# A change to a kernel

A Trainium2 kernel in raw Bass. Each change is traced through the code before it is run; then its result is given, and at the end why.

## The inputs

The reference program's inputs, by name, type and shape:

~~~text
x: float32 [8, 112, 256]
ctx_1024: float32 [8, 375, 256]
L0_attn_W_qk: float32 [256, 256]
L0_attn_W_v: float32 [256, 256]
L0_attn_alibi_slope: float32 [1]
L0_xattn_Wk: float32 [256, 256]
L0_xattn_Wv: float32 [256, 256]
L0_xattn_bv: float32 [256]
L0_xattn_Wq: float32 [256, 256]
L0_xattn_bq: float32 [256]
L0_xattn_Wo: float32 [256, 256]
L0_xattn_bo: float32 [256]
L0_ffn_gate_w: float32 [8, 256]
L0_ffn_gate_b: float32 [8]
L0_ffn_expert_bias: float32 [8]
L0_ffn_w1: float32 [8, 256, 1024]
L0_ffn_b1: float32 [8, 1024]
L0_ffn_w2: float32 [8, 1024, 256]
L0_ffn_b2: float32 [8, 256]
~~~

## The kernel

This version passes the check below. Parts that the changes do not touch are left out, as marked.

~~~python
from contextlib import ExitStack
import concourse.bass as bass
from concourse import mybir
F32 = mybir.dt.float32
BF16 = mybir.dt.bfloat16
F16 = mybir.dt.float16
I32 = mybir.dt.int32
U32 = mybir.dt.uint32
ALU = mybir.AluOpType
ACT = mybir.ActivationFunctionType
AX = mybir.AxisListType
P = 128
MASKED = -1.0e30
EPS = 1e-5
DROP = 4096
def decoder_layer(nc, x, ctx_in, w_qk, w_v, slope, wk, w_xv, bv, wq, bq, wo, bo,
                  gate_w, gate_b, expert_bias, w1, b1, w2, b2, out):
    B, S, D = x.shape
    SK = ctx_in.shape[1]
    E, _, F = w1.shape
    DC = D // P
    KC = 3
    SP_ = SK // KC
    FC = F // P
    FH = F // 2
    N = B * S
    TILES = -(-N // P)
    SLOTS = TILES + E - 1
    COLS = SLOTS + 2
    WE = 2 * DC * F
    BR = F + D
    SCALE = float(D) ** -0.5
    assert S <= P and SP_ * KC == SK and SP_ <= P and DC == 2 and FC * D == DC * F
    with ExitStack() as stack:
        def sb(name, shape, dt=F32):
            return stack.enter_context(nc.sbuf_tensor(name, shape, dt))
        def sem(name):
            return stack.enter_context(nc.semaphore(name))
        x2_rows = nc.dram_tensor("x2_rows", [N, D], F32, kind="Internal").ap()
        bias_parts = nc.dram_tensor("bias_parts", [3, E, BR], BF16, kind="Internal").ap()
        w_ex = sb("w_ex", [P, E * WE])
        bias_rows = sb("bias_rows", [P, E * BR], BF16)
        ident = sb("ident", [P, P])
        ones = sb("ones", [P, P])
# ... lines 45 to 49 left out
        wqk_s = sb("wqk_s", [P, DC, D])
        wvT = sb("wvT", [P, DC, D])
        a_x = sb("a_x", [P, DC, D])
        m_x = sb("m_x", [P, DC, D])
        c_x = sb("c_x", [P, DC])
        b_x = sb("b_x", [S, D])
        gwT = sb("gwT", [P, DC, E])
        gb = sb("gb", [S, E])
        shared = sb("shared", [P, 4480])
        raw = shared[:, 0:5 * DC * D].rearrange("p (n c d) -> p n c d", n=5, c=DC)
        raw_wv, raw_wo, raw_wq, raw_wk, raw_xv = (raw[:, n] for n in range(5))
        woT = shared[:, 2560:3072].rearrange("p (c d) -> p c d", c=DC)
        bst = shared[0:E, 3072:3072 + BR]
        gw_raw = sb("gw_raw", [E, D])
        gb_raw = sb("gb_raw", [S, 2, E])
        bq_col = sb("bq_col", [P, DC])
        bv_col = sb("bv_col", [P, DC])
        bv_wide = sb("bv_wide", [P, DC, S])
        bo_row = sb("bo_row", [1, D])
        slope_c = sb("slope_c", [S, 1])
        xw = [sb(f"xw{u}", [S, D]) for u in range(2)]
# ... lines 71 to 73 left out
        y1 = sb("y1", [S, D])
        x1 = sb("x1", [S, D])
        x1b = [sb(f"x1b{u}", [S, D]) for u in range(2)]
        x2 = sb("x2", [S, D])
        x2T = sb("x2T", [P, DC, S])
        cw_own = sb("cw_own", [SP_, KC, D])
        late = [(E - 1) * WE]
        def borrow(rows, *shape):
            n = shape[0] * (shape[1] if len(shape) == 2 else 1)
            v = w_ex[0:rows, late[0]:late[0] + n]
            late[0] += n
            assert late[0] <= E * WE
            return v.rearrange("p (a b) -> p a b", b=shape[1]) if len(shape) == 2 else v
        cw = [cw_own, borrow(SP_, KC, D)]
        xT = borrow(P, DC, S)
        gT = borrow(P, DC, S)
        uT = borrow(P, DC, S)
        x1T = borrow(P, DC, S)
# ... lines 92 to 97 left out
        st = sb("st", [P, 64])
        logit = sb("logit", [S, B, E])
        rt = sb("rt", [S, 2200])
        bpart = rt[0:E, 0:3 * BR // 2].bitcast(BF16).rearrange("p (n f) -> p n f", n=3)
# ... lines 102 to 119 left out
        bank = [stack.enter_context(nc.psum_tensor(f"bank{n}", [P, 512], F32)) for n in range(8)]
        def cols2(b, n=S):
            return bank[b][:, 0:DC * n].rearrange("p (c n) -> p c n", c=DC)
        names = """x_in0 x_in1 ctx_in0 ctx_in1 wqk_in wv_in weights_in small_in experts_in ident_ready ones_ready
            alibi_flat alibi_ready wide_ready tables_ready
            wvT_psum wvT_ready woT_psum woT_ready gwT_psum gwT_ready a_psum a_ready m_psum m_ready c_psum
            c_ready bx_psum bx_ready bias_split bias_stored bias_in bias_zeroed
# ... lines 127 to 133 left out
            hT0_psum hT1_psum hT0_ready hT1_ready y3_psum y3_ready y3_bn y3_agg y3_stats y3_rstd o_ready
            scattered0 scattered1 passed""".split()
        s = {n: sem(n) for n in names}
        x_in = [s["x_in0"], s["x_in1"]]
        c_in = [s["ctx_in0"], s["ctx_in1"]]
        gathered = [s["gathered0"], s["gathered1"]]
        scattered = [s["scattered0"], s["scattered1"]]
        idx_ready = [s["idx_ready0"], s["idx_ready1"]]
        oidx_ready = [s["oidx_ready0"], s["oidx_ready1"]]
        def wait(e, name, n):
            if not (isinstance(n, int) and n <= 0):
                e.wait_ge(s[name], n)
        def waited(e):
            e.sem_inc(s["passed"], 1)
        class Step:
            def __init__(self, t, u):
                self.t, self.u = t, u
                self.n = 2 * t + u
                self.a, self.b, self.c, self.d, self.g = (self.batch(k) for k in range(5))
            def batch(self, k):
                n = self.n - k
                return n if not isinstance(n, int) or 0 <= n < B else None
            def half(self, k):
                side = (self.u - k) % 2
                return side, self.t + (self.u - k - side) // 2
        STAGES = 5
        FULL = -(-(STAGES - 1) // 2)
        def run_steps(e, step, between=None):
            for n in range(2 * FULL):
                if between:
                    between(n)
                step(Step(n // 2, n % 2))
            with e.Fori(FULL, B // 2) as t:
                for u in range(2):
                    step(Step(t, u))
            for n in range(B, B + STAGES - 1):
                step(Step(n // 2, n % 2))
        block = stack.enter_context(nc.Block())
        @block.sync
        def _(sp):
            def load_x(k, step):
                side, before = step.half(k)
                if not (isinstance(before, int) and before == 0):
                    sp.wait_ge(s["y1_ready"], step.n - k - 1)
                sp.dma_start(xw[side][:, :], x[bass.ds(step.n - k, 1), :, :].rearrange("o s d -> (o s) d")).then_inc(x_in[side], 16)
            def load_ctx(k, step):
                side, before = step.half(k)
                if not (isinstance(before, int) and before == 0):
                    sp.wait_ge(s["ccT_psum"], step.n - k - 1)
                sp.dma_start(cw[side].rearrange("p c d -> p (c d)") if side else cw[side][:, :, :].rearrange("p c d -> p (c d)"),
                             ctx_in[bass.ds(step.n - k, 1), :, :].rearrange("o (p c) d -> (o p) (c d)", c=KC)).then_inc(c_in[side], 16)
            def load_weight(dst, src, name):
                sp.dma_start(dst, src.rearrange("(c p) e -> p c e", p=P)).then_inc(s[name], 16)
            def step(p):
                if p.g is not None:
                    sp.wait_ge(s["x2_ready"], p.g + 1)
                    sp.dma_start(x2_rows[bass.ds(p.g * S, S), :], x2[:, :]).then_inc(s["x2_stored"], 16)
                if p.batch(1) is not None and not (isinstance(p.n, int) and p.n < 3):
                    load_ctx(1, p)
                if p.batch(-1) is not None and not (isinstance(p.n, int) and p.n < 1):
                    load_x(-1, p)
            sp.sem_inc(s["x2_stored"], 16)
            load_x(0, Step(0, 0))
            load_weight(wqk_s[:, :, :], w_qk, "wqk_in")
            load_weight(raw_wv, w_v, "wv_in")
            load_x(0, Step(0, 1))
            for dst, src in ((raw_wo, wo), (raw_wq, wq), (raw_wk, wk), (raw_xv, w_xv)):
                load_weight(dst, src, "weights_in")
            load_ctx(0, Step(0, 0))
            load_ctx(0, Step(0, 1))
            for n in range(2 * FULL):
                step(Step(n // 2, n % 2))
            with sp.Fori(FULL, B // 2 - 1) as t:
                for u in range(2):
                    step(Step(t, u))
            for n in range(B - 2, B + STAGES - 1):
                step(Step(n // 2, n % 2))
        @block.gpsimd
        def _(pool):
            pool.memset(ident[:, :], 0.0).then_inc(s["ident_ready"], 1)
            pool.wait_ge(s["ident_ready"], 1)
            pool.affine_select(out=ident[:, :], in_=ident[:, :], compare_op=ALU.not_equal, fill=1.0, base=0,
                               pattern=[[-1, P]], channel_multiplier=1).then_inc(s["ident_ready"], 1)
            def rstd(n, k, rows):
                pool.wait_ge(s[f"y{n}_stats"], k + 1)
                pool.tensor_tensor(st[0:rows, 8 * n + 2:8 * n + 3], st[0:rows, 8 * n + 2:8 * n + 3], st[0:rows, 40:41],
                                   ALU.pow).then_inc(s[f"y{n}_rstd"], 1)
            def add_bias(p):
                side, before = p.half(2)
                pool.wait_ge(s["x1_ready"], p.c + 1)
                if not (isinstance(before, int) and before == 0):
                    pool.wait_ge(s["y2_ready"], p.c - 1)
                pool.wait_ge(s["bx_ready"], 1)
                pool.tensor_tensor(x1b[side][:, :], x1[:, :], b_x[:, :], ALU.add).then_inc(s["x1b_ready"], 1)
            pool.iota(iota_i[:, 0:P], pattern=[[1, P]], base=0, channel_multiplier=-1).then_inc(s["ones_ready"], 1)
            pool.iota(iota_i[:, P:2 * P], pattern=[[1, P]], base=0, channel_multiplier=0).then_inc(s["ones_ready"], 1)
            pool.iota(iota_i[:, 2 * P:2 * P + B], pattern=[[S, B]], base=0, channel_multiplier=1).then_inc(s["ones_ready"], 1)
            pool.memset(st[:, 40:41], -0.5).then_inc(s["ones_ready"], 1)
            pool.memset(ones[:, :], 1.0).then_inc(s["ones_ready"], 1)
            pool.memset(ones3[:, :], 0.0).then_inc(s["ident_ready"], 1)
            pool.memset(ones16[:, :], 1.0).then_inc(s["ones_ready"], 1)
            pool.wait_ge(s["ident_ready"], 3)
            pool.memset(ones3[0:3, :], 1.0).then_inc(s["ones_ready"], 1)
            pool.wait_ge(s["ones_ready"], 7)
            pool.affine_select(out=low16[:, :], in_=ones16[:, :], compare_op=ALU.is_gt, fill=0.0, base=0,
                               pattern=[[1, P]], channel_multiplier=-1).then_inc(s["ones_ready"], 1)
            pool.wait_ge(s["alibi_flat"], 1)
            pool.affine_select(out=alibi[:, :], in_=alibi[:, :], compare_op=ALU.is_ge, fill=MASKED, base=0,
                               pattern=[[-1, S]], channel_multiplier=1).then_inc(s["alibi_ready"], 1)
            pool.memset(bias_rows[:, :].bitcast(F32), 0.0).then_inc(s["bias_zeroed"], 1)
            pool.wait_ge(s["bias_split"], 1)
            pool.dma_start(bias_parts.rearrange("n e f -> e n f"), bpart[:, :, :]).then_inc(s["bias_stored"], 16)
            pool.wait_ge(s["bias_stored"], 16)
            pool.wait_ge(s["bias_zeroed"], 1)
            pool.dma_start(bias_rows[0:3, :], bias_parts.rearrange("n e f -> n (e f)")).then_inc(s["bias_in"], 16)
            def step(p):
                if p.c is not None:
                    rstd(1, p.c, S)
                if p.g is not None:
                    rstd(2, p.g, S)
                if p.c is not None:
                    add_bias(p)
            run_steps(pool, step)
            last_row = pool.to_reg(N - 1)
            def gather(u, k):
                pool.wait_ge(idx_ready[u], k + 1)
                waited(pool)
                pool.indirect_dma_start(xg[u], None, x2_rows, bass.IndirectOffsetOnAxis(ap=idx_in[u][:, :].bitcast(U32), axis=0),
                                        bounds_check=last_row, oob_is_err=False).then_inc(gathered[u], 16)
            def keep(u, k):
                pool.wait_ge(gathered[u], 16 * (k + 1))
                pool.wait_ge(s["y3_ready"], 2 * k + u + 1)
                waited(pool)
                pool.tensor_scalar(x_keep, xg[u], 1.0, 0.0, ALU.mult, ALU.add).then_inc(s["kept"], 1)
                pool.wait_ge(s["xgT_psum"], 2 * k + u + 1)
            pool.wait_ge(s["x2_stored"], 16 * (B + 1))
# ... lines 270 to 273 left out
            with pool.Fori(0, SLOTS // 2) as t:
                for u in range(2):
                    with pool.If(2 * t + u < used):
                        keep(u, t)
                        gather(u, t + 1)
                        pool.wait_ge(s["y3_stats"], 2 * t + u + 1)
                        pool.tensor_tensor(st[:, 26:27], st[:, 26:27], st[:, 40:41], ALU.pow).then_inc(s["y3_rstd"], 1)
                        pool.wait_ge(s["o_ready"], 2 * t + u + 1)
                        pool.wait_ge(oidx_ready[u], t + 1)
# ... lines 283 to 291 left out
        def _(act):
            def load_expert(e):
                act.dma_start(w_ex[:, bass.ds(e * WE, WE // 2)].rearrange("p (c f) -> p c f", c=DC),
                              w1[bass.ds(e, 1), :, :].rearrange("o (c p) f -> p (o c) f", p=P)).then_inc(s["experts_in"], 16)
                act.dma_start(w_ex[:, bass.ds(e * WE + WE // 2, WE // 2)].rearrange("p (c d) -> p c d", c=FC),
                              w2[bass.ds(e, 1), :, :].rearrange("o (c p) d -> p (o c) d", p=P)).then_inc(s["experts_in"], 16)
            def copy(dst, src, scale=1.0):
                return act.activation(dst, src, ACT.Copy, scale=scale)
            def step(p):
                if not isinstance(p.n, int) or 1 <= p.n < B:
                    load_expert(p.n - 1)
                if p.b is not None:
                    act.wait_ge(s["pT_psum"], p.b + 1)
                    copy(pT[:, :], bank[1][0:S, 0:S]).then_inc(s["pT_ready"], 1)
                if p.d is not None:
                    act.wait_ge(s["pcT_psum"], p.d + 1)
                    copy(pcT[:, :, :], bank[2][0:SP_, 0:KC * S].rearrange("p (c n) -> p c n", c=KC)).then_inc(s["pcT_ready"], 1)
                if p.b is not None:
                    act.wait_ge(s["uT_psum"], p.b + 1)
                    copy(uT[:, :, :], cols2(4)).then_inc(s["uT_ready"], 1)
                if p.a is not None:
                    act.wait_ge(s["xT_psum"], p.a + 1)
                    copy(xT[:, :, :], cols2(0)).then_inc(s["xT_ready"], 1)
                if p.d is not None:
                    act.wait_ge(s["ccT_psum"], p.d + 1)
                    copy(ccT[:, :, :], cols2(1)).then_inc(s["ccT_ready"], 1)
                if p.c is not None:
                    act.wait_ge(s["x1T_psum"], p.c + 1)
                    copy(x1T[:, :, :], cols2(3)).then_inc(s["x1T_ready"], 1)
                if p.a is not None:
                    act.wait_ge(s["gT_psum"], p.a + 1)
                    copy(gT[:, :, :], cols2(0), SCALE).then_inc(s["gT_ready"], 1)
                if p.g is not None:
                    act.wait_ge(s["x2T_psum"], p.g + 1)
                    copy(x2T[:, :, :], cols2(7)).then_inc(s["x2T_ready"], 1)
                if p.c is not None:
                    act.wait_ge(s["cT_psum"], p.c + 1)
                    copy(cT[:, 0, :], bank[5][:, 0:SK]).then_inc(s["cT_ready"], 1)
                    act.wait_ge(s["rT_psum"], p.c + 1)
                    act.wait_ge(s["c_ready"], 1)
                    for d in range(DC):
                        act.activation(rT[:, d, :], cols2(2)[:, d, :], ACT.Identity, bias=c_x[:, d:d + 1]).then_inc(s["rT_ready"], 1)
                if p.a is not None:
                    act.wait_ge(s["sc_max"], p.a + 1)
                    act.activation(pr[:, :], sc[:, :], ACT.Exp, bias=st[0:S, 0:1], accum_out=st[0:S, 1:2]).then_inc(s["p_ready"], 1)
                if p.c is not None:
                    act.wait_ge(s["sc2_max"], p.c + 1)
                    act.activation(pc[:, :], bank[5][0:S, 0:SK], ACT.Exp, bias=st[0:S, 2:3], accum_out=st[0:S, 3:4]).then_inc(s["pc_ready"], 1)
            def between(n):
                if n != 1:
                    return
                act.wait_ge(s["wvT_psum"], 1)
                copy(wvT[:, :, :], bank[4][:, :].rearrange("p (c d) -> p c d", c=DC)).then_inc(s["wvT_ready"], 1)
                act.wait_ge(s["woT_psum"], 1)
                copy(woT, bank[5][:, :].rearrange("p (c d) -> p c d", c=DC)).then_inc(s["woT_ready"], 1)
                act.wait_ge(s["a_psum"], 1)
                copy(a_x[:, :, :], bank[6][:, :].rearrange("p (c d) -> p c d", c=DC), SCALE).then_inc(s["a_ready"], 1)
                act.wait_ge(s["gwT_psum"], 1)
                copy(gwT[:, :, :], bank[2][:, 0:DC * E].rearrange("p (c d) -> p c d", c=DC)).then_inc(s["gwT_ready"], 1)
                act.wait_ge(s["m_psum"], 1)
                copy(m_x[:, :, :], bank[7][:, :].rearrange("p (c d) -> p c d", c=DC)).then_inc(s["m_ready"], 1)
                act.wait_ge(s["c_psum"], 1)
                copy(c_x[:, :], bank[5][:, 0:DC], SCALE).then_inc(s["c_ready"], 1)
                act.wait_ge(s["bx_psum"], 1)
                copy(b_x[:, :], bank[6][0:S, 0:D]).then_inc(s["bx_ready"], 1)
            for dst, src in ((gw_raw[:, :], gate_w), (bst[:, 0:F], b1), (bst[:, F:BR], b2),
                             (gb_raw[:, 0, :], gate_b.partition_broadcast(S)),
                             (gb_raw[:, 1, :], expert_bias.partition_broadcast(S)),
                             (slope_c[:, :], slope.partition_broadcast(S)),
                             (bo_row[:, :], bo.rearrange("(o d) -> o d", o=1)),
                             (bq_col[:, :], bq.rearrange("(c p) -> p c", p=P)),
                             (bv_col[:, :], bv.rearrange("(c p) -> p c", p=P))):
                act.dma_start(dst, src, allow_slow_non_contiguous=True).then_inc(s["small_in"], 16)
            run_steps(act, step, between)
            act.wait_ge(s["out2_psum"], B)
            act.wait_ge(s["x2_ready"], B)
            load_expert(E - 1)
            def xg_evacuated(n):
                act.wait_ge(s["xgT_psum"], n + 1)
                copy(xgT, cols2(6, P)).then_inc(s["xgT_ready"], 1)
            xg_evacuated(0)
            act.wait_ge(s["used_ready"], 1)
            used = act.value_load(slots_used[0:1, 0:1], min_val=TILES, max_val=SLOTS)
            with act.Fori(0, SLOTS // 2) as t:
                for u in range(2):
                    n = 2 * t + u
                    with act.If(n < used):
# ... lines 379 to 383 left out
                        act.wait_ge(s["hT1_psum"], n + 1)
                        copy(hidT[:, FC // 2:FC, :], bank[3][:, :].rearrange("p (c n) -> p c n", c=FC // 2)).then_inc(s["hT1_ready"], 1)
        @block.vector
        def _(dve):
            done = [0]
            def link(ins):
                done[0] += 1
                ins.then_inc(s["route"], 1)
                dve.wait_ge(s["route"], done[0])
            dve.wait_ge(s["ones_ready"], 8)
            dve.wait_ge(s["small_in"], 16 * 9)
            dve.tensor_copy(num[:, :], iota_i[0:S, P:2 * P])
            dve.tensor_copy(num16[:, :], iota_i[0:S, P:2 * P])
            link(dve.tensor_copy(sc[:, :], iota_i[0:S, 0:S]))
            dve.tensor_scalar(alibi[:, :], sc[:, :], slope_c[:, 0:1], None, ALU.mult).then_inc(s["alibi_flat"], 1)
            dve.tensor_tensor(gb[:, :], gb_raw[:, 0, :], gb_raw[:, 1, :], ALU.add).then_inc(s["logit_ready"], 1)
            dve.tensor_copy(bv_wide[:, :, :], bv_col[:, :].unsqueeze(2).to_broadcast([P, DC, S])).then_inc(s["wide_ready"], 1)
            def ln_mean(n, y, rows, k):
                part = st[0:rows, 38 + 6 * n:44 + 6 * n]
                dve.wait_ge(s[f"y{n}_ready"], k + 1 + (n == 3))
                dve.bn_stats(part, y).then_inc(s[f"y{n}_bn"], 1)
            def ln_merge(n, rows, k):
                part = st[0:rows, 38 + 6 * n:44 + 6 * n]
                dve.wait_ge(s[f"y{n}_bn"], k + 1)
                waited(dve)
                dve.bn_aggr(st[0:rows, 8 * n + 1:8 * n + 3], part).then_inc(s[f"y{n}_agg"], 1)
            def ln_var(n, rows, k):
                dve.wait_ge(s[f"y{n}_agg"], k + 1)
                dve.tensor_scalar(st[0:rows, 8 * n + 2:8 * n + 3], st[0:rows, 8 * n + 2:8 * n + 3], EPS, None,
                                  ALU.add).then_inc(s[f"y{n}_stats"], 1)
            def ln_apply(n, dst, y, rows, k):
                dve.wait_ge(s[f"y{n}_rstd"], k + 1)
                return dve.tensor_scalar(dst, y, st[0:rows, 8 * n + 1:8 * n + 2], st[0:rows, 8 * n + 2:8 * n + 3],
                                         ALU.subtract, ALU.mult)
            def step(p):
                if p.b is not None:
                    dve.wait_ge(s["p_ready"], p.b + 1)
                    dve.reciprocal(st[0:S, 4:5], st[0:S, 1:2]).then_inc(s["p_inv"], 1)
                if p.d is not None:
                    dve.wait_ge(s["pc_ready"], p.d + 1)
                    dve.reciprocal(st[0:S, 5:6], st[0:S, 3:4]).then_inc(s["pc_inv"], 1)
                if p.c is not None:
                    if not (isinstance(p.c, int) and p.c == 0):
                        dve.wait_ge(s["x1b_ready"], p.c)
                    ln_apply(1, x1[:, :], y1[:, :], S, p.c).then_inc(s["x1_ready"], 1)
                if p.g is not None:
                    dve.wait_ge(s["x2_stored"], 16 * p.g + 16)
                    ln_apply(2, x2[:, :], y2[:, :], S, p.g).then_inc(s["x2_ready"], 1)
                if p.c is not None:
                    dve.wait_ge(s["cT_psum"], p.c + 1)
                    dve.tensor_copy(cT[:, 1, :], bank[6][:, 0:SK]).then_inc(s["cT_ready"], 1)
                if p.a is not None:
                    dve.wait_ge(s["sc_psum"], p.a + 1)
                    dve.wait_ge(s["alibi_ready"], 1)
                    dve.tensor_tensor(sc[:, :], bank[3][0:S, 0:S], alibi[:, :], ALU.add).then_inc(s["sc_biased"], 1)
                    dve.wait_ge(s["sc_biased"], p.a + 1)
                    dve.tensor_reduce(st[0:S, 0:1], sc[:, :], AX.X, ALU.max, negate=True).then_inc(s["sc_max"], 1)
                if p.g is not None:
                    dve.wait_ge(s["gate_psum"], p.g + 1)
                    dve.wait_ge(s["logit_ready"], 1)
                    dve.tensor_tensor(logit[:, bass.ds(p.g, 1), :].rearrange("p o e -> p (o e)"), bank[7][0:S, 0:E],
                                      gb[:, :], ALU.add).then_inc(s["logit_ready"], 1)
                if p.c is not None:
                    dve.wait_ge(s["sc2_psum"], p.c + 1)
                    dve.tensor_reduce(st[0:S, 2:3], bank[5][0:S, 0:SK], AX.X, ALU.max, negate=True).then_inc(s["sc2_max"], 1)
                if p.b is not None:
                    dve.wait_ge(s["out1_psum"], p.b + 1)
                    dve.wait_ge(s["p_inv"], p.b + 1)
                    dve.scalar_tensor_tensor(y1[:, :], bank[4][0:S, 0:D], st[0:S, 4:5], xw[p.half(1)[0]][:, :],
                                             ALU.mult, ALU.add).then_inc(s["y1_ready"], 1)
                    ln_mean(1, y1[:, :], S, p.b)
                if p.d is not None:
                    dve.wait_ge(s["out2_psum"], p.d + 1)
                    dve.wait_ge(s["pc_inv"], p.d + 1)
                    dve.wait_ge(s["x1b_ready"], p.d + 1)
                    dve.scalar_tensor_tensor(y2[:, :], bank[6][0:S, 0:D], st[0:S, 5:6], x1b[p.half(3)[0]][:, :],
                                             ALU.mult, ALU.add).then_inc(s["y2_ready"], 1)
                if p.b is not None:
                    ln_merge(1, S, p.b)
                if p.d is not None:
                    ln_mean(2, y2[:, :], S, p.d)
                if p.b is not None:
                    ln_var(1, S, p.b)
                if p.d is not None:
                    ln_merge(2, S, p.d)
                    ln_var(2, S, p.d)
            def between(n):
                if n != 1:
                    return
                hi, mid, low = (bpart[:, n, :] for n in range(3))
                link(dve.tensor_copy(hi, bst))
                link(dve.tensor_tensor(bst, bst, hi, ALU.subtract))
                link(dve.tensor_copy(mid, bst))
                link(dve.tensor_tensor(bst, bst, mid, ALU.subtract))
                dve.tensor_copy(low, bst).then_inc(s["bias_split"], 1)
            run_steps(dve, step, between)
            at = [0]
            def room(*shape):
                n = 1
                for d in shape:
                    n *= d
                v = rt[:, at[0]:at[0] + n]
                at[0] += n
                if len(shape) == 2:
                    v = v.rearrange("p (a b) -> p a b", b=shape[1])
                if len(shape) == 3:
                    v = v.rearrange("p (a b c) -> p a b c", b=shape[1], c=shape[2])
                return v
            order = [0]
            def do(ins, *after):
                order[0] += 1
                ins.then_inc(s["route2"], 1)
                return order[0]
            def need(n):
                dve.wait_ge(s["route2"], n)
            def rows(v, n):
                return v.unsqueeze(1).to_broadcast([S, n, v.shape[-1]])
            def cols(v, n):
                return v.unsqueeze(2).to_broadcast([S, v.shape[-1], n])
# ... lines 503 to 607 left out
        def _(pe):
            def mm(dst, lhsT, rhs, k, last):
                return pe.matmul(dst, lhsT, rhs, start=(k == 0), stop=(k == last))
            def project(dst, weights, act_T):
                for e in range(DC):
                    for d in range(DC):
                        last = mm(dst[:, e, :], weights[:, d, e * P:(e + 1) * P], act_T[:, d, :], d, DC - 1)
                return last
            def flip(b, src, rows):
                for d in range(DC):
                    last = pe.transpose(cols2(b, rows)[:, d, :], src[:, d * P:(d + 1) * P], ident[0:rows, 0:rows])
                return last
            def flip_weights(b, src):
                dst = bank[b][:, :].rearrange("p (c d) -> p c d", c=DC)
                for d in range(DC):
                    for e in range(DC):
                        last = pe.transpose(dst[:, d, e * P:(e + 1) * P], src[:, e, d * P:(d + 1) * P], ident[:, :])
                return last
            def step(p):
                if p.b is not None:
                    pe.wait_ge(s["p_ready"], p.b + 1)
                    pe.transpose(bank[1][0:S, 0:S], pr[:, :], ident[0:S, 0:S]).then_inc(s["pT_psum"], 1)
                if p.d is not None:
                    pe.wait_ge(s["pc_ready"], p.d + 1)
# ... lines 632 to 634 left out
                if p.b is not None:
                    pe.wait_ge(s["pT_ready"], p.b + 1)
                    if not (isinstance(p.b, int) and p.b == 0):
                        pe.wait_ge(s["y1_ready"], p.b)
                    for d in range(DC):
                        last = mm(cols2(4)[:, d, :], xw[p.half(1)[0]][:, d * P:(d + 1) * P], pT[:, :], 0, 0)
                    last.then_inc(s["uT_psum"], 1)
                if p.a is not None:
                    side, before = p.half(0)
                    pe.wait_ge(x_in[side], 16 * (before + 1))
                    flip(0, xw[side], S).then_inc(s["xT_psum"], 1)
                if p.d is not None:
                    side, _ = p.half(3)
                    pe.wait_ge(s["pcT_ready"], p.d + 1)
# ... lines 649 to 652 left out
                if p.c is not None:
                    pe.wait_ge(s["x1_ready"], p.c + 1)
                    pe.wait_ge(s["sc_biased"], p.c + 2 if p.batch(1) is not None else B)
                    flip(3, x1, S).then_inc(s["x1T_psum"], 1)
                if p.a is not None:
                    pe.wait_ge(s["xT_ready"], p.a + 1)
                    pe.wait_ge(s["wqk_in"], 16)
                    project(cols2(0), wqk_s, xT).then_inc(s["gT_psum"], 1)
                if p.g is not None:
                    pe.wait_ge(s["x2_ready"], p.g + 1)
                    pe.wait_ge(s["logit_ready"], p.g + 1)
                    flip(7, x2, S).then_inc(s["x2T_psum"], 1)
                if p.c is not None:
                    side, before = p.half(2)
# ... lines 667 to 699 left out
                        last = mm(bank[6][0:S, 0:D], ccT[:, d, :], m_x[:, d, :], d, DC - 1)
                    last.then_inc(s["out2_psum"], 1)
            def between(n):
                if n != 1:
                    return
                pe.wait_ge(s["wv_in"], 16)
                flip_weights(4, raw_wv).then_inc(s["wvT_psum"], 1)
                pe.wait_ge(s["weights_in"], 16 * 4)
                flip_weights(5, raw_wo).then_inc(s["woT_psum"], 1)
                for d in range(DC):
                    for e in range(DC):
                        last = mm(bank[6][:, d * D:(d + 1) * D], raw_wq[:, e, d * P:(d + 1) * P], raw_wk[:, e, :], e, DC - 1)
                last.then_inc(s["a_psum"], 1)
                pe.wait_ge(s["small_in"], 16 * 9)
                for d in range(DC):
                    last = pe.transpose(bank[2][:, d * E:(d + 1) * E], gw_raw[:, d * P:(d + 1) * P], ident[0:E, 0:E])
                last.then_inc(s["gwT_psum"], 1)
                pe.wait_ge(s["woT_ready"], 1)
                for d in range(DC):
                    for e in range(DC):
                        last = mm(bank[7][:, d * D:(d + 1) * D], raw_xv[:, e, d * P:(d + 1) * P], woT[:, e, :], e, DC - 1)
                last.then_inc(s["m_psum"], 1)
                for d in range(DC):
                    for e in range(DC):
                        last = mm(bank[5][:, d:d + 1], raw_wk[:, e, d * P:(d + 1) * P], bq_col[:, e:e + 1], e, DC - 1)
                last.then_inc(s["c_psum"], 1)
                pe.wait_ge(s["a_ready"], 1)
                pe.wait_ge(s["wide_ready"], 1)
                pe.wait_ge(s["ones_ready"], 8)
                for e in range(DC):
                    mm(bank[6][0:S, 0:D], bv_wide[:, e, :], woT[:, e, :], e, DC)
                mm(bank[6][0:S, 0:D], ones[0:1, 0:S], bo_row[:, :], DC, DC).then_inc(s["bx_psum"], 1)
                for name in ("wvT_ready", "m_ready", "gwT_ready", "c_ready", "bx_ready"):
                    pe.wait_ge(s[name], 1)
            pe.wait_ge(s["ident_ready"], 3)
            run_steps(pe, step, between)
            pe.wait_ge(s["hot_ready"], 1)
# ... lines 737 to 748 left out
            def flip_rows(u, k):
                pe.wait_ge(gathered[u], 16 * (k + 1))
                flip(6, xg[u], P).then_inc(s["xgT_psum"], 1)
            flip_rows(0, 0)
            pe.wait_ge(s["used_ready"], 2)
# ... lines 754 to 782 left out
_INS = ["x", "ctx_1024", "L0_attn_W_qk", "L0_attn_W_v", "L0_attn_alibi_slope", "L0_xattn_Wk", "L0_xattn_Wv",
        "L0_xattn_bv", "L0_xattn_Wq", "L0_xattn_bq", "L0_xattn_Wo", "L0_xattn_bo", "L0_ffn_gate_w", "L0_ffn_gate_b",
        "L0_ffn_expert_bias", "L0_ffn_w1", "L0_ffn_b1", "L0_ffn_w2", "L0_ffn_b2"]
def kernel(**inputs):
# ... lines 787 to 791 left out
    for name in _INS:
        a = np.ascontiguousarray(inputs[name])
        arrays[f"in_{name}"] = a
        args.append(nc.dram_tensor(f"in_{name}", a.shape, mybir.dt.from_np(a.dtype), kind="ExternalInput").ap())
    out = nc.dram_tensor("out_0", inputs["x"].shape, F32, kind="ExternalOutput").ap()
# ... lines 797 to 800 left out
~~~

## The check

Each version is built for the chip and then run in the instruction-level simulator with its race detector on. The run must end, and the outputs must be finite and agree with the reference within bounds. A version can fail by a data race, a semaphore race, a deadlock, NaN or inf, wrong values, a read of memory that it has not written, or a refusal by the build. The simulator fills memory that was never written with NaN and refuses most reads of bytes that still belong to an earlier tile. The race detector takes semaphore waits and drains, with what follows from them, as order. Queue order serves between TensorE's matmuls and transposes, except in the row-tile case below; on another engine it does not order a compute instruction's write after an earlier compute instruction's read, whatever the distance. It also counts as data races, when nothing orders them, two engines on one PSUM bank and 32-partition quadrant, reads included; two matmuls from different row tiles of one tiling mode into one bank and quadrant; and two Pool instructions in which different Q7 cores both read or both write the same 16 partitions, the cores being counted from each operand's start partition. A wait on an engine's compute instruction covers its earlier compute instructions. Most reads of SBUF or PSUM bytes last written under another tensor's name are refused, padding included.

## Change 1, to the kernel above

~~~diff
--- before.py
+++ after.py
@@ -77,7 +77,8 @@
         x2 = sb("x2", [S, D])
         x2T = sb("x2T", [P, DC, S])
         cw_own = sb("cw_own", [SP_, KC, D])
-        late = [(E - 1) * WE]
+        LATE = 2
+        late = [(E - LATE) * WE]
         def borrow(rows, *shape):
             n = shape[0] * (shape[1] if len(shape) == 2 else 1)
             v = w_ex[0:rows, late[0]:late[0] + n]
@@ -85,6 +86,7 @@
             assert late[0] <= E * WE
             return v.rearrange("p (a b) -> p a b", b=shape[1]) if len(shape) == 2 else v
         cw = [cw_own, borrow(SP_, KC, D)]
+        x_all = borrow(S, B, D)
         xT = borrow(P, DC, S)
         gT = borrow(P, DC, S)
         uT = borrow(P, DC, S)
@@ -120,7 +122,8 @@
         bank = [stack.enter_context(nc.psum_tensor(f"bank{n}", [P, 512], F32)) for n in range(8)]
         def cols2(b, n=S):
             return bank[b][:, 0:DC * n].rearrange("p (c n) -> p c n", c=DC)
-        names = """x_in0 x_in1 ctx_in0 ctx_in1 wqk_in wv_in weights_in small_in experts_in ident_ready ones_ready
+        names = """x0_in x_in xw_ready ctx_in0 ctx_in1 wqk_in wv_in
+            slope_in a_in m_in gate_in bias_raw_in experts_in ident_ready ones_ready
             alibi_flat alibi_ready wide_ready tables_ready
             wvT_psum wvT_ready woT_psum woT_ready gwT_psum gwT_ready a_psum a_ready m_psum m_ready c_psum
             c_ready bx_psum bx_ready bias_split bias_stored bias_in bias_zeroed
@@ -134,7 +137,6 @@
             hT0_psum hT1_psum hT0_ready hT1_ready y3_psum y3_ready y3_bn y3_agg y3_stats y3_rstd o_ready
             scattered0 scattered1 passed""".split()
         s = {n: sem(n) for n in names}
-        x_in = [s["x_in0"], s["x_in1"]]
         c_in = [s["ctx_in0"], s["ctx_in1"]]
         gathered = [s["gathered0"], s["gathered1"]]
         scattered = [s["scattered0"], s["scattered1"]]
@@ -171,43 +173,43 @@
         block = stack.enter_context(nc.Block())
         @block.sync
         def _(sp):
-            def load_x(k, step):
-                side, before = step.half(k)
-                if not (isinstance(before, int) and before == 0):
-                    sp.wait_ge(s["y1_ready"], step.n - k - 1)
-                sp.dma_start(xw[side][:, :], x[bass.ds(step.n - k, 1), :, :].rearrange("o s d -> (o s) d")).then_inc(x_in[side], 16)
             def load_ctx(k, step):
                 side, before = step.half(k)
                 if not (isinstance(before, int) and before == 0):
                     sp.wait_ge(s["ccT_psum"], step.n - k - 1)
                 sp.dma_start(cw[side].rearrange("p c d -> p (c d)") if side else cw[side][:, :, :].rearrange("p c d -> p (c d)"),
                              ctx_in[bass.ds(step.n - k, 1), :, :].rearrange("o (p c) d -> (o p) (c d)", c=KC)).then_inc(c_in[side], 16)
-            def load_weight(dst, src, name):
-                sp.dma_start(dst, src.rearrange("(c p) e -> p c e", p=P)).then_inc(s[name], 16)
+            def load(name, dst, src):
+                sp.dma_start(dst, src, allow_slow_non_contiguous=True).then_inc(s[name], 16)
+            def load_weight(name, dst, src):
+                load(name, dst, src.rearrange("(c p) e -> p c e", p=P))
             def step(p):
                 if p.g is not None:
                     sp.wait_ge(s["x2_ready"], p.g + 1)
                     sp.dma_start(x2_rows[bass.ds(p.g * S, S), :], x2[:, :]).then_inc(s["x2_stored"], 16)
                 if p.batch(1) is not None and not (isinstance(p.n, int) and p.n < 3):
                     load_ctx(1, p)
-                if p.batch(-1) is not None and not (isinstance(p.n, int) and p.n < 1):
-                    load_x(-1, p)
             sp.sem_inc(s["x2_stored"], 16)
-            load_x(0, Step(0, 0))
-            load_weight(wqk_s[:, :, :], w_qk, "wqk_in")
-            load_weight(raw_wv, w_v, "wv_in")
-            load_x(0, Step(0, 1))
-            for dst, src in ((raw_wo, wo), (raw_wq, wq), (raw_wk, wk), (raw_xv, w_xv)):
-                load_weight(dst, src, "weights_in")
+            load("x0_in", x_all[:, 0, :], x[0])
+            load_weight("wqk_in", wqk_s[:, :, :], w_qk)
+            load("slope_in", slope_c[:, :], slope.partition_broadcast(S))
+            load("x_in", x_all[:, 1:B, :], x[1:B].rearrange("b s d -> s b d"))
+            load_weight("wv_in", raw_wv, w_v)
+            load_weight("a_in", raw_wq, wq)
+            load_weight("a_in", raw_wk, wk)
+            load("a_in", bq_col[:, :], bq.rearrange("(c p) -> p c", p=P))
             load_ctx(0, Step(0, 0))
+            load_weight("m_in", raw_wo, wo)
+            load_weight("m_in", raw_xv, w_xv)
+            load("m_in", bv_col[:, :], bv.rearrange("(c p) -> p c", p=P))
+            load("m_in", bo_row[:, :], bo.rearrange("(o d) -> o d", o=1))
             load_ctx(0, Step(0, 1))
-            for n in range(2 * FULL):
-                step(Step(n // 2, n % 2))
-            with sp.Fori(FULL, B // 2 - 1) as t:
-                for u in range(2):
-                    step(Step(t, u))
-            for n in range(B - 2, B + STAGES - 1):
-                step(Step(n // 2, n % 2))
+            load("gate_in", gw_raw[:, :], gate_w)
+            load("gate_in", gb_raw[:, 0, :], gate_b.partition_broadcast(S))
+            load("gate_in", gb_raw[:, 1, :], expert_bias.partition_broadcast(S))
+            load("bias_raw_in", bst[:, 0:F], b1)
+            load("bias_raw_in", bst[:, F:BR], b2)
+            run_steps(sp, step)
         @block.gpsimd
         def _(pool):
             pool.memset(ident[:, :], 0.0).then_inc(s["ident_ready"], 1)
@@ -241,19 +243,31 @@
             pool.affine_select(out=alibi[:, :], in_=alibi[:, :], compare_op=ALU.is_ge, fill=MASKED, base=0,
                                pattern=[[-1, S]], channel_multiplier=1).then_inc(s["alibi_ready"], 1)
             pool.memset(bias_rows[:, :].bitcast(F32), 0.0).then_inc(s["bias_zeroed"], 1)
-            pool.wait_ge(s["bias_split"], 1)
-            pool.dma_start(bias_parts.rearrange("n e f -> e n f"), bpart[:, :, :]).then_inc(s["bias_stored"], 16)
+            def copy_x(p):
+                side, _ = p.half(0)
+                if isinstance(p.a, int):
+                    pool.wait_ge(s["x_in" if p.a else "x0_in"], 16)
+                if not (isinstance(p.a, int) and p.a < 2):
+                    pool.wait_ge(s["uT_psum"], p.a - 1)
+                pool.tensor_tensor(xw[side][:, :], x_all[:, bass.ds(p.a, 1), :].rearrange("p o d -> p (o d)"),
+                                   ones[0:S, 0:1].to_broadcast([S, D]), ALU.mult).then_inc(s["xw_ready"], 1)
+            def step(p):
+                if p.a is not None:
+                    copy_x(p)
+                if p.c is not None:
+                    rstd(1, p.c, S)
+                if p.g is not None:
+                    rstd(2, p.g, S)
+                if p.c is not None:
+                    add_bias(p)
+            def between(n):
+                if n == 3:
+                    pool.wait_ge(s["bias_split"], 1)
+                    pool.dma_start(bias_parts.rearrange("n e f -> e n f"), bpart[:, :, :]).then_inc(s["bias_stored"], 16)
+            run_steps(pool, step, between)
             pool.wait_ge(s["bias_stored"], 16)
             pool.wait_ge(s["bias_zeroed"], 1)
             pool.dma_start(bias_rows[0:3, :], bias_parts.rearrange("n e f -> n (e f)")).then_inc(s["bias_in"], 16)
-            def step(p):
-                if p.c is not None:
-                    rstd(1, p.c, S)
-                if p.g is not None:
-                    rstd(2, p.g, S)
-                if p.c is not None:
-                    add_bias(p)
-            run_steps(pool, step)
             last_row = pool.to_reg(N - 1)
             def gather(u, k):
                 pool.wait_ge(idx_ready[u], k + 1)
@@ -298,8 +312,8 @@
             def copy(dst, src, scale=1.0):
                 return act.activation(dst, src, ACT.Copy, scale=scale)
             def step(p):
-                if not isinstance(p.n, int) or 1 <= p.n < B:
-                    load_expert(p.n - 1)
+                if not isinstance(p.n, int) or LATE <= p.n < B:
+                    load_expert(p.n - LATE)
                 if p.b is not None:
                     act.wait_ge(s["pT_psum"], p.b + 1)
                     copy(pT[:, :], bank[1][0:S, 0:S]).then_inc(s["pT_ready"], 1)
@@ -338,34 +352,28 @@
                     act.wait_ge(s["sc2_max"], p.c + 1)
                     act.activation(pc[:, :], bank[5][0:S, 0:SK], ACT.Exp, bias=st[0:S, 2:3], accum_out=st[0:S, 3:4]).then_inc(s["pc_ready"], 1)
             def between(n):
-                if n != 1:
-                    return
-                act.wait_ge(s["wvT_psum"], 1)
-                copy(wvT[:, :, :], bank[4][:, :].rearrange("p (c d) -> p c d", c=DC)).then_inc(s["wvT_ready"], 1)
-                act.wait_ge(s["woT_psum"], 1)
-                copy(woT, bank[5][:, :].rearrange("p (c d) -> p c d", c=DC)).then_inc(s["woT_ready"], 1)
-                act.wait_ge(s["a_psum"], 1)
-                copy(a_x[:, :, :], bank[6][:, :].rearrange("p (c d) -> p c d", c=DC), SCALE).then_inc(s["a_ready"], 1)
-                act.wait_ge(s["gwT_psum"], 1)
-                copy(gwT[:, :, :], bank[2][:, 0:DC * E].rearrange("p (c d) -> p c d", c=DC)).then_inc(s["gwT_ready"], 1)
-                act.wait_ge(s["m_psum"], 1)
-                copy(m_x[:, :, :], bank[7][:, :].rearrange("p (c d) -> p c d", c=DC)).then_inc(s["m_ready"], 1)
-                act.wait_ge(s["c_psum"], 1)
-                copy(c_x[:, :], bank[5][:, 0:DC], SCALE).then_inc(s["c_ready"], 1)
-                act.wait_ge(s["bx_psum"], 1)
-                copy(b_x[:, :], bank[6][0:S, 0:D]).then_inc(s["bx_ready"], 1)
-            for dst, src in ((gw_raw[:, :], gate_w), (bst[:, 0:F], b1), (bst[:, F:BR], b2),
-                             (gb_raw[:, 0, :], gate_b.partition_broadcast(S)),
-                             (gb_raw[:, 1, :], expert_bias.partition_broadcast(S)),
-                             (slope_c[:, :], slope.partition_broadcast(S)),
-                             (bo_row[:, :], bo.rearrange("(o d) -> o d", o=1)),
-                             (bq_col[:, :], bq.rearrange("(c p) -> p c", p=P)),
-                             (bv_col[:, :], bv.rearrange("(c p) -> p c", p=P))):
-                act.dma_start(dst, src, allow_slow_non_contiguous=True).then_inc(s["small_in"], 16)
+                if n == 1:
+                    act.wait_ge(s["wvT_psum"], 1)
+                    copy(wvT[:, :, :], bank[4][:, :].rearrange("p (c d) -> p c d", c=DC)).then_inc(s["wvT_ready"], 1)
+                if n == 2:
+                    act.wait_ge(s["a_psum"], 1)
+                    copy(a_x[:, :, :], bank[6][:, :].rearrange("p (c d) -> p c d", c=DC), SCALE).then_inc(s["a_ready"], 1)
+                    act.wait_ge(s["c_psum"], 1)
+                    copy(c_x[:, :], bank[5][:, 0:DC], SCALE).then_inc(s["c_ready"], 1)
+                    act.wait_ge(s["woT_psum"], 1)
+                    copy(woT, bank[7][:, :].rearrange("p (c d) -> p c d", c=DC)).then_inc(s["woT_ready"], 1)
+                if n == 3:
+                    act.wait_ge(s["m_psum"], 1)
+                    copy(m_x[:, :, :], bank[6][:, :].rearrange("p (c d) -> p c d", c=DC)).then_inc(s["m_ready"], 1)
+                    act.wait_ge(s["gwT_psum"], 1)
+                    copy(gwT[:, :, :], bank[2][:, 0:DC * E].rearrange("p (c d) -> p c d", c=DC)).then_inc(s["gwT_ready"], 1)
+                    act.wait_ge(s["bx_psum"], 1)
+                    copy(b_x[:, :], bank[7][0:S, 0:D]).then_inc(s["bx_ready"], 1)
             run_steps(act, step, between)
             act.wait_ge(s["out2_psum"], B)
             act.wait_ge(s["x2_ready"], B)
-            load_expert(E - 1)
+            for e in range(E - LATE, E):
+                load_expert(e)
             def xg_evacuated(n):
                 act.wait_ge(s["xgT_psum"], n + 1)
                 copy(xgT, cols2(6, P)).then_inc(s["xgT_ready"], 1)
@@ -391,13 +399,11 @@
                 ins.then_inc(s["route"], 1)
                 dve.wait_ge(s["route"], done[0])
             dve.wait_ge(s["ones_ready"], 8)
-            dve.wait_ge(s["small_in"], 16 * 9)
+            dve.wait_ge(s["slope_in"], 16)
             dve.tensor_copy(num[:, :], iota_i[0:S, P:2 * P])
             dve.tensor_copy(num16[:, :], iota_i[0:S, P:2 * P])
             link(dve.tensor_copy(sc[:, :], iota_i[0:S, 0:S]))
             dve.tensor_scalar(alibi[:, :], sc[:, :], slope_c[:, 0:1], None, ALU.mult).then_inc(s["alibi_flat"], 1)
-            dve.tensor_tensor(gb[:, :], gb_raw[:, 0, :], gb_raw[:, 1, :], ALU.add).then_inc(s["logit_ready"], 1)
-            dve.tensor_copy(bv_wide[:, :, :], bv_col[:, :].unsqueeze(2).to_broadcast([P, DC, S])).then_inc(s["wide_ready"], 1)
             def ln_mean(n, y, rows, k):
                 part = st[0:rows, 38 + 6 * n:44 + 6 * n]
                 dve.wait_ge(s[f"y{n}_ready"], k + 1 + (n == 3))
@@ -449,7 +455,10 @@
                 if p.b is not None:
                     dve.wait_ge(s["out1_psum"], p.b + 1)
                     dve.wait_ge(s["p_inv"], p.b + 1)
-                    dve.scalar_tensor_tensor(y1[:, :], bank[4][0:S, 0:D], st[0:S, 4:5], xw[p.half(1)[0]][:, :],
+                    dve.wait_ge(s["x0_in"], 16)
+                    dve.wait_ge(s["x_in"], 16)
+                    dve.scalar_tensor_tensor(y1[:, :], bank[4][0:S, 0:D], st[0:S, 4:5],
+                                             x_all[:, bass.ds(p.b, 1), :].rearrange("p o d -> p (o d)"),
                                              ALU.mult, ALU.add).then_inc(s["y1_ready"], 1)
                     ln_mean(1, y1[:, :], S, p.b)
                 if p.d is not None:
@@ -468,8 +477,14 @@
                     ln_merge(2, S, p.d)
                     ln_var(2, S, p.d)
             def between(n):
-                if n != 1:
+                if n == 1:
+                    dve.wait_ge(s["m_in"], 16 * 4)
+                    dve.tensor_copy(bv_wide[:, :, :], bv_col[:, :].unsqueeze(2).to_broadcast([P, DC, S])).then_inc(s["wide_ready"], 1)
+                    dve.wait_ge(s["gate_in"], 16 * 3)
+                    dve.tensor_tensor(gb[:, :], gb_raw[:, 0, :], gb_raw[:, 1, :], ALU.add).then_inc(s["logit_ready"], 1)
+                if n != 2:
                     return
+                dve.wait_ge(s["bias_raw_in"], 16 * 2)
                 hi, mid, low = (bpart[:, n, :] for n in range(3))
                 link(dve.tensor_copy(hi, bst))
                 link(dve.tensor_tensor(bst, bst, hi, ALU.subtract))
@@ -640,9 +655,8 @@
                         last = mm(cols2(4)[:, d, :], xw[p.half(1)[0]][:, d * P:(d + 1) * P], pT[:, :], 0, 0)
                     last.then_inc(s["uT_psum"], 1)
                 if p.a is not None:
-                    side, before = p.half(0)
-                    pe.wait_ge(x_in[side], 16 * (before + 1))
-                    flip(0, xw[side], S).then_inc(s["xT_psum"], 1)
+                    pe.wait_ge(s["xw_ready"], p.a + 1)
+                    flip(0, xw[p.half(0)[0]], S).then_inc(s["xT_psum"], 1)
                 if p.d is not None:
                     side, _ = p.half(3)
                     pe.wait_ge(s["pcT_ready"], p.d + 1)
@@ -700,37 +714,41 @@
                         last = mm(bank[6][0:S, 0:D], ccT[:, d, :], m_x[:, d, :], d, DC - 1)
                     last.then_inc(s["out2_psum"], 1)
             def between(n):
-                if n != 1:
-                    return
-                pe.wait_ge(s["wv_in"], 16)
-                flip_weights(4, raw_wv).then_inc(s["wvT_psum"], 1)
-                pe.wait_ge(s["weights_in"], 16 * 4)
-                flip_weights(5, raw_wo).then_inc(s["woT_psum"], 1)
-                for d in range(DC):
+                if n == 1:
+                    pe.wait_ge(s["wv_in"], 16)
+                    flip_weights(4, raw_wv).then_inc(s["wvT_psum"], 1)
+                    pe.wait_ge(s["wvT_ready"], 1)
+                if n == 2:
+                    pe.wait_ge(s["a_in"], 16 * 3)
+                    for d in range(DC):
+                        for e in range(DC):
+                            last = mm(bank[6][:, d * D:(d + 1) * D], raw_wq[:, e, d * P:(d + 1) * P], raw_wk[:, e, :], e, DC - 1)
+                    last.then_inc(s["a_psum"], 1)
+                    for d in range(DC):
+                        for e in range(DC):
+                            last = mm(bank[5][:, d:d + 1], raw_wk[:, e, d * P:(d + 1) * P], bq_col[:, e:e + 1], e, DC - 1)
+                    last.then_inc(s["c_psum"], 1)
+                    pe.wait_ge(s["m_in"], 16 * 4)
+                    flip_weights(7, raw_wo).then_inc(s["woT_psum"], 1)
+                    pe.wait_ge(s["a_ready"], 1)
+                    pe.wait_ge(s["c_ready"], 1)
+                if n == 3:
+                    pe.wait_ge(s["woT_ready"], 1)
+                    for d in range(DC):
+                        for e in range(DC):
+                            last = mm(bank[6][:, d * D:(d + 1) * D], raw_xv[:, e, d * P:(d + 1) * P], woT[:, e, :], e, DC - 1)
+                    last.then_inc(s["m_psum"], 1)
+                    pe.wait_ge(s["gate_in"], 16 * 3)
+                    for d in range(DC):
+                        last = pe.transpose(bank[2][:, d * E:(d + 1) * E], gw_raw[:, d * P:(d + 1) * P], ident[0:E, 0:E])
+                    last.then_inc(s["gwT_psum"], 1)
+                    pe.wait_ge(s["wide_ready"], 1)
+                    pe.wait_ge(s["ones_ready"], 8)
                     for e in range(DC):
-                        last = mm(bank[6][:, d * D:(d + 1) * D], raw_wq[:, e, d * P:(d + 1) * P], raw_wk[:, e, :], e, DC - 1)
-                last.then_inc(s["a_psum"], 1)
-                pe.wait_ge(s["small_in"], 16 * 9)
-                for d in range(DC):
-                    last = pe.transpose(bank[2][:, d * E:(d + 1) * E], gw_raw[:, d * P:(d + 1) * P], ident[0:E, 0:E])
-                last.then_inc(s["gwT_psum"], 1)
-                pe.wait_ge(s["woT_ready"], 1)
-                for d in range(DC):
-                    for e in range(DC):
-                        last = mm(bank[7][:, d * D:(d + 1) * D], raw_xv[:, e, d * P:(d + 1) * P], woT[:, e, :], e, DC - 1)
-                last.then_inc(s["m_psum"], 1)
-                for d in range(DC):
-                    for e in range(DC):
-                        last = mm(bank[5][:, d:d + 1], raw_wk[:, e, d * P:(d + 1) * P], bq_col[:, e:e + 1], e, DC - 1)
-                last.then_inc(s["c_psum"], 1)
-                pe.wait_ge(s["a_ready"], 1)
-                pe.wait_ge(s["wide_ready"], 1)
-                pe.wait_ge(s["ones_ready"], 8)
-                for e in range(DC):
-                    mm(bank[6][0:S, 0:D], bv_wide[:, e, :], woT[:, e, :], e, DC)
-                mm(bank[6][0:S, 0:D], ones[0:1, 0:S], bo_row[:, :], DC, DC).then_inc(s["bx_psum"], 1)
-                for name in ("wvT_ready", "m_ready", "gwT_ready", "c_ready", "bx_ready"):
-                    pe.wait_ge(s[name], 1)
+                        mm(bank[7][0:S, 0:D], bv_wide[:, e, :], woT[:, e, :], e, DC)
+                    mm(bank[7][0:S, 0:D], ones[0:1, 0:S], bo_row[:, :], DC, DC).then_inc(s["bx_psum"], 1)
+                    for name in ("m_ready", "gwT_ready", "bx_ready"):
+                        pe.wait_ge(s[name], 1)
             pe.wait_ge(s["ident_ready"], 3)
             run_steps(pe, step, between)
             pe.wait_ge(s["hot_ready"], 1)
~~~

### Trace

1. The hunks, in order.
- `late` starts at `(E - 2) * WE`, and `x_all = borrow(S, B, D)` is new inside `w_ex`.
- Names: `x_in0`, `x_in1`, `weights_in` and `small_in` go. `x0_in`, `x_in`, `xw_ready`, `slope_in`, `a_in`, `m_in`, `gate_in` and `bias_raw_in` come.
- SP: `load_x` goes, all small loads move here, and the loop becomes `run_steps(sp, step)`.
- Pool: `copy_x` fills `xw`. The bias store moves to `between(3)`, and its completion wait moves after the loop.
- ACT: experts load two steps late, and its evacuations are spread over n = 1, 2, 3. Banks used are 4; 6, 5, 7; then 6, 2, 7.
- DVE: `y1` reads `x_all`, `gb` and `bv_wide` move to n = 1, and the bias split moves to n = 2.
- PE: it waits on `xw_ready`, and weight work is spread over n = 1, 2, 3.

2. Experts. The old steps 1 to B-1 loaded 0 to B-2, and E-1 came last, so E = B. Now steps 2 to B-1 load 0 to B-3, then `for e in range(E - LATE, E)` loads the last two. The count for `experts_in` remains 32·E. The old borrows fitted in one WE. The new `x_all` takes B·D elements. The FC/2 chunks of P in one bank suggest F = 1024, WE = 4096, and 2·WE then leaves room. No tensor is added, so the SBUF total stays.

3. Does the load of expert E-2 overwrite a live `x_all`? DVE's last read is the `y1` of batch B-1, before `x2_ready` = B. Pool's last read is `copy_x(B-1)`, on whose `xw_ready` PE waits before reaching `out2_psum` = B. ACT waits for both counts, which closes it.

4. Loads. `a_in` has wq, wk, bq: 48. `m_in` has wo, xv, bv, bo: 64. `gate_in` has three: 48. `bias_raw_in` has two: 32. Each wait asks for its full total, so partial increments of several DMAs cannot satisfy it. `x0_in` and `x_in` hold one DMA each. Context loads: n = 3 loads batch 2 into side 0 after `ccT_psum` ≥ 1; n = B loads batch B-1 after `ccT_psum` ≥ B-2. The set loaded is 2 to B-1, as before.

5. `copy_x`. Batch 0 waits `x0_in`; 1, 2 and 3 wait `x_in`; the dynamic trips follow on the same engine. Batch 2 overwrites `xw[0]` after `uT_psum` ≥ 1, which is batch 0's `uT` matmul in PE step 1. Batch B-1 waits B-2, meaning batch B-3. The PE flip of the same buffer is earlier on PE. DVE no longer reads `xw`. The operand `ones[0:S, 0:1]` is SBUF, written before Pool's `ones_ready` ≥ 7 wait. Both inputs and the output start at partition 0, so each Q7 core keeps its own partitions. Multiplication by 1.0 is exact.

6. Can Pool's step 2 deadlock? `add_bias` waits for `bx_ready`, now made in ACT and PE `between(3)`. Before that wait, Pool has issued `copy_x(2)` and `rstd(1, 0)`, all that PE and DVE step 2 need of Pool. DVE first waits `x1b_ready` ≥ 1 in step 3. PE therefore reaches `between(3)`, ACT copies bank 7, and Pool proceeds. Pool's `between(3)` waits `bias_split` from DVE `between(2)`, which needs no Pool step 3. There is no cycle.

7. Banks. n = 1 uses bank 4 and PE waits `wvT_ready` before `uT`. n = 2 uses 6, 5 and 7; no stage c or d has run, and PE waits `a_ready` and `c_ready` before step 2 uses 6 and 5. Bank 7 holds `woT` until `woT_ready` at n = 3, before `bx`. At n = 3 the `m` matmuls enter bank 6, which DVE read for `cT[:, 1, :]` in step 2, and `gwT` enters bank 2, which ACT read for `rT`. The PE waits on `cT_ready` and `rT_ready` are partly left out: lines 667 to 699. The score matmul consumes both operands in that same step. PE then waits `m_ready`, `gwT_ready` and `bx_ready`, so step 3 is covered.

8. First reads of moved values. `m_x` is first used by stage d at step 3, after `m_ready`. `gwT` is used at step 4. `c_x` is read after `c_ready`. `gb` is made before `logit_ready` = 1, and PE's `logit_ready` ≥ g+1 keeps its count. `bv_wide` follows the complete `m_in`.

9. The removed order around the bias store. `bpart` is `rt[0:E, 0:3 * BR // 2]`, and the Pool DMA reads it to write `bias_parts`. Before the change, Pool ran `pool.wait_ge(s["bias_stored"], 16)` before `run_steps`. Every later `y1_rstd` and `y2_rstd` increment therefore implied that the DMA had finished reading `rt`, and DVE waited for those. Now the DMA is issued in `between(3)` and the wait stands after `run_steps(pool, step, between)`. The steps' Pool increments say that the DMA was issued, not that it ended. The Trainium skill's DMA page says that only the full semaphore count shows a DMA has completed.

10. Who writes `rt` next? After its loop DVE sets `at = [0]`, and `room` hands out `rt[:, at[0]:at[0] + n]`, so the first routing table starts at column 0 and covers partitions 0 to E-1, the bytes the DMA reads. DVE's last waits in the loop are `y2_rstd` and `x2_stored`. The latter comes from SP's stores, which wait only for `x2_ready`. Neither leads to `bias_stored`. Does anything else close it? Pool's post-loop wait helps only those who wait for a later Pool instruction, and none is printed on DVE before the tables. The start of the routing is left out (lines 503 to 607), so an explicit `bias_stored` wait there is not visible; the old chain did not need one.

11. The other side of that store: `bias_rows` is loaded after `bias_stored` and `bias_zeroed`, in Pool order, and signals `bias_in`. That direction is sound.

12. Weighing. Expert reuse, `xw` reuse and the Pool step 2 wait close on printed lines, and so does the bank schedule but for the PE waits on `cT_ready` and `rT_ready` that are left out. What remains is the DMA read of `bpart` against DVE's first routing write of `rt`: the moved wait removed the only printed order between them. Real time would be long, but the detector counts order alone. The forecast is a data race there, tempered by the routing lines that are not shown.

Verdict before the run: it fails with a data race (chance of passing: 46 in 100).

### Result

The version passed the check.

## Why change 1 passed

A near version deadlocked:

~~~text
DeadlockException: Deadlock detected!
simulate(): machine quiescent with 21 timeline(s) still parked — deadlock:
  core 0 I-1193: parked on SemWait { wait: SyncWait { sync_type: semaphore, id: 102, ant_name: Some("xw_ready"), wait_mode: sem_ge_imm, wait_value: Some(1), wait_reg: None }, receive_overhead_ns: 29 }
  core 0 I-153: parked on SemWait { wait: SyncWait { sync_type: semaphore, id: 133, ant_name: Some("bias_split"), wait_mode: sem_ge_imm, wait_value: Some(1), wait_reg: None }, receive_overhead_ns: 8 }
[cut]
~~~

From that version to this one:

~~~diff
--- before.py
+++ after.py
@@ -244,9 +244,4 @@
                                pattern=[[-1, S]], channel_multiplier=1).then_inc(s["alibi_ready"], 1)
             pool.memset(bias_rows[:, :].bitcast(F32), 0.0).then_inc(s["bias_zeroed"], 1)
-            pool.wait_ge(s["bias_split"], 1)
-            pool.dma_start(bias_parts.rearrange("n e f -> e n f"), bpart[:, :, :]).then_inc(s["bias_stored"], 16)
-            pool.wait_ge(s["bias_stored"], 16)
-            pool.wait_ge(s["bias_zeroed"], 1)
-            pool.dma_start(bias_rows[0:3, :], bias_parts.rearrange("n e f -> n (e f)")).then_inc(s["bias_in"], 16)
             def copy_x(p):
                 side, _ = p.half(0)
@@ -266,5 +261,12 @@
                 if p.c is not None:
                     add_bias(p)
-            run_steps(pool, step)
+            def between(n):
+                if n == 3:
+                    pool.wait_ge(s["bias_split"], 1)
+                    pool.dma_start(bias_parts.rearrange("n e f -> e n f"), bpart[:, :, :]).then_inc(s["bias_stored"], 16)
+            run_steps(pool, step, between)
+            pool.wait_ge(s["bias_stored"], 16)
+            pool.wait_ge(s["bias_zeroed"], 1)
+            pool.dma_start(bias_rows[0:3, :], bias_parts.rearrange("n e f -> n (e f)")).then_inc(s["bias_in"], 16)
             last_row = pool.to_reg(N - 1)
             def gather(u, k):
~~~

The easiest break was a deadlock at start-up. The batches now reach PE through Pool: PE step 0 waits `pe.wait_ge(s["xw_ready"], p.a + 1)`, and only `copy_x` raises it.

DVE signals `bias_split` in `between(2)`, after its steps 0 and 1. Step 0 there waits for `sc_psum`, which needs PE step 0.

The near version placed `pool.wait_ge(s["bias_split"], 1)` before `run_steps`, so Pool waited for DVE, DVE for PE, and PE for Pool's first `copy_x`. The message agrees: I-1193 is parked on `xw_ready` at 1, I-153 on `bias_split` at 1. It names no engines, but these are likely PE and Pool.

This version waits in Pool's `if n == 3:`. By then Pool has issued `copy_x` for batches 0, 1 and 2, all that DVE needs to reach `between(2)`. In the kernel before the change the early wait was harmless because SP filled `xw` by `load_x`, and Pool's first loop work was at n = 2.

The rule comes from the code: a wait must not precede, on its engine, work that its own signal depends on.

For the later reuse of `rt`, the run reported no race. The printed lines do not show which order covers it.

On a chip. No chip run of this version is shown, and a pass in the simulator leaves that open.

The trace in hindsight. Steps 9 and 10 led the forecast astray. Step 9 rightly found that the rstd increments no longer imply `bias_stored`. Step 10 then passed from "none is printed on DVE before the tables" to a race, adding "the old chain did not need one". That an explicit wait was unnecessary earlier says nothing about this version. Step 10 also misnamed DVE's last waits in the loop: in the last step the waits for `gate_psum` and `logit_ready` follow those for `x2_stored` and `y2_rstd`, and it never followed the first of them. The printed lines neither prove nor exclude the order, so step 12 should have kept this open instead of ranking it first.

Step 6 did close the deadlock: `bias_split` comes from `between(2)` and "needs no Pool step 3". It did not ask why the wait had moved. Placing the removed `pool.wait_ge(s["bias_split"], 1)` ahead of the new `copy_x` shows the cycle on printed lines, and so explains the move that step 9 read only as lost order.

Step 2 said two WE leave room without printing B. What guards the space is `assert late[0] <= E * WE`.

To carry over. When an engine takes over feeding the first stage of a pipeline, trace every wait it performs before its first product and check that none depends on that product. When a DMA's completion wait moves later, an order that no printed line shows is an open question, not a found race.
